# A change to a kernel

A Trainium2 kernel in raw Bass. Each change is traced through the code before it is run; then its result is given, and at the end why.

## The reference

~~~python
import numpy as np
import jax
import jax.numpy as jnp
def _softmax(x, axis=-1):
    return jax.nn.softmax(x, axis=axis)
def _gelu(x):
    return jax.nn.gelu(x, approximate=True)
def _silu(x):
    return jax.nn.silu(x)
def _sigmoid(x):
    return jax.nn.sigmoid(x)
def _layernorm(x, axis=-1, eps=1e-05):
    m = jnp.mean(x, axis=axis, keepdims=True)
    v = jnp.var(x, axis=axis, keepdims=True)
    return (x - m) / jnp.sqrt(v + eps)
def _scatter_add(tgt, idx, src, axis=0):
    return tgt.at[idx].add(src)
def _segment_sum(src, seg, n):
    return jax.ops.segment_sum(src, seg, n)
kernel_name = 'mk_recurrent_d1_jaxref_r8_8d5eb6'
def setup_inputs(seed: int=0):
    np.random.seed(seed)
    _w = jnp.asarray
    def _L0_attn_setup():
        import jax, jax.numpy as jnp
        import numpy as np
        H = 512
        D_IN = 1024
        N = 16
        K = 4
        R = 32
        EPS = 1e-06
        def rms_forward(x, eps=EPS):
            xf = x.astype(jnp.float32)
            var = jnp.mean(xf * xf, axis=-1, keepdims=True)
            return (xf * jax.lax.rsqrt(var + eps)).astype(x.dtype)
        key = jax.random.key(seed)
        ks = jax.random.split(key, 10)
        s = 0.02
        hidden_states = jax.random.normal(ks[0], (2, 128, H), dtype=jnp.float32)
        W_in = jax.random.normal(ks[1], (2 * D_IN, H), dtype=jnp.float32) * s
        conv_w = jax.random.normal(ks[2], (D_IN, K), dtype=jnp.float32) * 0.2
        conv_b = jax.random.normal(ks[3], (D_IN,), dtype=jnp.float32) * 0.02
        W_x = jax.random.normal(ks[4], (R + 2 * N, D_IN), dtype=jnp.float32) * s
        W_dt = jax.random.normal(ks[5], (D_IN, R), dtype=jnp.float32) * s
        b_dt = jax.random.normal(ks[6], (D_IN,), dtype=jnp.float32) * 0.02
        A_log = jnp.log(jnp.broadcast_to(jnp.arange(1, N + 1, dtype=jnp.float32)[None, :], (D_IN, N)))
        D = jnp.ones((D_IN,), dtype=jnp.float32)
        W_out = jax.random.normal(ks[7], (H, D_IN), dtype=jnp.float32) * s
        return {'hidden_states': hidden_states, 'W_in': W_in, 'conv_w': conv_w, 'conv_b': conv_b, 'W_x': W_x, 'W_dt': W_dt, 'b_dt': b_dt, 'A_log': A_log, 'D': D, 'W_out': W_out}
    _L0_attn_in = _L0_attn_setup()
    def _L0_ffn_setup():
        import jax, jax.numpy as jnp
        import numpy as np
        TOP_K = 2
        key = jax.random.key(seed)
        k1, k2, k3 = jax.random.split(key, 3)
        B, S, H, O, E = (32, 1, 512, 512, 8)
        x = jax.random.normal(k1, (B, S, H), dtype=jnp.float32)
        gate_w = jax.random.normal(k2, (H, E), dtype=jnp.float32) * 0.02
        expert_w = jax.random.normal(k3, (E, H, O), dtype=jnp.float32) * 0.02
        return {'x': x, 'gate_w': gate_w, 'expert_w': expert_w}
    _L0_ffn_in = _L0_ffn_setup()
    _d = {'L0_attn_hidden_states': _L0_attn_in['hidden_states'], 'L0_attn_W_in': _L0_attn_in['W_in'], 'L0_attn_conv_w': _L0_attn_in['conv_w'], 'L0_attn_conv_b': _L0_attn_in['conv_b'], 'L0_attn_W_x': _L0_attn_in['W_x'], 'L0_attn_W_dt': _L0_attn_in['W_dt'], 'L0_attn_b_dt': _L0_attn_in['b_dt'], 'L0_attn_A_log': _L0_attn_in['A_log'], 'L0_attn_D': _L0_attn_in['D'], 'L0_attn_W_out': _L0_attn_in['W_out'], 'L0_ffn_gate_w': _L0_ffn_in['gate_w'], 'L0_ffn_expert_w': _L0_ffn_in['expert_w']}
    _x0 = _d['L0_attn_hidden_states']
    _d['L0_attn_hidden_states'] = jax.random.normal(jax.random.fold_in(jax.random.key(seed), 1), (2, 1024, 512), dtype=_x0.dtype)
    del _x0
    return _d
def reference(L0_attn_hidden_states, L0_attn_W_in, L0_attn_conv_w, L0_attn_conv_b, L0_attn_W_x, L0_attn_W_dt, L0_attn_b_dt, L0_attn_A_log, L0_attn_D, L0_attn_W_out, L0_ffn_gate_w, L0_ffn_expert_w):
    def _L0_attn_ref(hidden_states, W_in, conv_w, conv_b, W_x, W_dt, b_dt, A_log, D, W_out):
        import jax, jax.numpy as jnp
        import numpy as np
        H = 512
        D_IN = 1024
        N = 16
        K = 4
        R = 32
        EPS = 1e-06
        def rms_forward(x, eps=EPS):
            xf = x.astype(jnp.float32)
            var = jnp.mean(xf * xf, axis=-1, keepdims=True)
            return (xf * jax.lax.rsqrt(var + eps)).astype(x.dtype)
        b, L, _ = hidden_states.shape
        proj = hidden_states @ W_in.T
        x, gate = (proj[..., :D_IN], proj[..., D_IN:])
        xpad = jnp.pad(x, ((0, 0), (K - 1, 0), (0, 0)))
        xc = conv_b
        for j in range(K):
            xc = xc + conv_w[:, j] * xpad[:, j:j + L, :]
        x = jax.nn.silu(xc)
        ssm = x @ W_x.T
        ts, Bm, Cm = (ssm[..., :R], ssm[..., R:R + N], ssm[..., R + N:])
        ts = rms_forward(ts)
        Bm = rms_forward(Bm)
        Cm = rms_forward(Cm)
        dt = jax.nn.softplus(ts @ W_dt.T + b_dt)
        A = -jnp.exp(A_log.astype(jnp.float32))
        def step(state, inp):
            dt_t, B_t, C_t, u_t = inp
            dA = jnp.exp(dt_t[..., None] * A)
            state = state * dA + (dt_t * u_t)[..., None] * B_t[:, None, :]
            y = jnp.einsum('bdn,bn->bd', state, C_t)
            return (state, y)
        init = jnp.zeros((b, D_IN, N), dtype=jnp.float32)
        xs = (dt.transpose(1, 0, 2), Bm.transpose(1, 0, 2), Cm.transpose(1, 0, 2), x.transpose(1, 0, 2))
        _, ys = jax.lax.scan(step, init, xs)
        y = ys.transpose(1, 0, 2) + x * D
        y = y * jax.nn.silu(gate)
        return y @ W_out.T
    def _L0_ffn_ref(x, gate_w, expert_w):
        import jax, jax.numpy as jnp
        import numpy as np
        TOP_K = 2
        E = expert_w.shape[0]
        gate_logits = jnp.einsum('bsh,he->bse', x, gate_w)
        top_vals, top_idx = jax.lax.top_k(gate_logits, TOP_K)
        probs = jax.nn.softmax(top_vals, axis=-1)
        onehot = jax.nn.one_hot(top_idx, E, dtype=x.dtype)
        w_e = jnp.einsum('bsk,bske->bse', probs, onehot)
        expert_out = jnp.einsum('bsh,eho->bseo', x, expert_w)
        out = jnp.einsum('bseo,bse->bso', expert_out, w_e)
        return out
    x = L0_attn_hidden_states
    xn = _layernorm(x, axis=-1)
    s = _L0_attn_ref(xn, L0_attn_W_in, L0_attn_conv_w, L0_attn_conv_b, L0_attn_W_x, L0_attn_W_dt, L0_attn_b_dt, L0_attn_A_log, L0_attn_D, L0_attn_W_out)
    g = _silu(_L0_ffn_ref(xn, L0_ffn_gate_w, L0_ffn_expert_w))
    x = x + s * g
    return x
_drawn_inputs = setup_inputs
def setup_inputs(seed=0):
    import zlib
    import numpy as np
    out = dict(_drawn_inputs(seed))
    spreads = {'L0_attn_D': (1.0, 0.6)}
    factors = {'L0_attn_W_in': 5.904,
     'L0_attn_conv_w': 5.01,
     'L0_attn_conv_b': 8.0,
     'L0_attn_W_x': 5.56,
     'L0_attn_W_dt': 8.0,
     'L0_attn_b_dt': 8.0,
     'L0_attn_A_log': 8.0,
     'L0_attn_W_out': 5.007,
     'L0_ffn_gate_w': 5.901,
     'L0_ffn_expert_w': 5.058}
    for name, (base, spread) in spreads.items():
        noise = np.random.default_rng([zlib.crc32(name.encode()), seed]).standard_normal(out[name].shape)
        drawn = base * np.exp(spread * noise) if base else spread * noise
        out[name] = jnp.asarray(drawn.astype(out[name].dtype))
    for name, factor in factors.items():
        out[name] = (out[name] * factor).astype(out[name].dtype)
    return out
~~~

## The kernel

This version passes the check below. Parts that the changes do not touch are left out, as marked.

~~~python
from contextlib import ExitStack
import concourse.bass as bass
from concourse import mybir
F32 = mybir.dt.float32
I32 = mybir.dt.int32
ALU = mybir.AluOpType
ACT = mybir.ActivationFunctionType
AX_X = mybir.AxisListType.X
P = 128
BATCH, SEQ, H = 2, 1024, 512
D_IN, N, K, R, E = 1024, 16, 4, 32, 8
TOK = BATCH * SEQ
TC = 512
NCH = TOK // TC
PER_ROW = SEQ // TC
NT = D_IN // P
HK = H // P
TT = TC // P
NG = 4
NQ = N // NG
CH = P // NG
NR = P // CH
UNITS = NR * NQ
# ... lines 24 to 29 stand in the diff
RING = 4
LAST_NORMS = 12
VECTOR_TURNS = (7, 8, 9)
WARM = 26
REP = 16 * NR
RT = SEQ // P
SLOTS = 2 * RT + E - 1
ROWS = SLOTS * P
CONSTS = 2 * P + SLOTS + RT + P + BATCH * (E + 1)
FOUR_QUADS = (4, 6, 20, 22)
POOL_QUADS = {n: (0, 1, 2, 3) if n in FOUR_QUADS else (0, 1, 2) for n in range(TILES) if 2 <= n % (PER_ROW * NT) < 14}
POOL_QUADS[15], POOL_QUADS[30] = (0, 1), (0,)
# ... lines 42 to 48 stand in the diff
    return sum(j not in VECTOR_TURNS for j in range(k))
def vector_turns(k):
    return k - act_turns(k)
def pe_log(k):
    return 2 <= k < TILES and k not in VECTOR_LOG
def pe_logs(k):
    return sum(pe_log(j) for j in range(k))
def slots_at(c, t):
    return SLOT_STEPS[c // PER_ROW].get(NT * (c % PER_ROW) + t, (None, None))
def early_x(c, t):
    return EARLY_X.get(t) if c < NCH - 1 else None
def late_x(c, t):
    return LATE_X.get(t) if c < NCH - 1 else None
def pool_pairs(m):
    return sum(on_pool(k) for k in range(m))
def on_pool(m):
    return m % NQ in POOL_QUADS.get(m // NQ, ())
def dve_pairs(m):
    return m - pool_pairs(m)
def kept_states(m):
    c, rest = divmod(m, NQ * NT)
    kept = 2 * NQ * NT * ((c + 1) // 2)
    return kept + (2 * rest if c % PER_ROW < PER_ROW - 1 else 0)
def scan_moe(nc, x, wx_in, wg_in, wdt_in, wxp, wring, gate_w, means, a_log, conv_w, conv_b, d_skip,
             token_ids, route_consts, bc_dram, rep_rows, xn_rows, xnT_rows, order, slot_rows, s_rows, out):
    with ExitStack() as ctx:
# ... lines 75 to 78 left out
        def sem(name):
            return ctx.enter_context(nc.semaphore(name))
        xnT = sb("xnT", 2, HK, TC)
        w_out = sb("w_out", NT, H)
        drive = sb("drive", RING, NR, TC)
        rep = sb("rep", 2, NR, 2, TC)
# ... lines 85 to 91 left out
        xy = sb("xy", 2, NT, TC)
        gate = sb("gate", TC)
        moe = sb("moe", TT, H)
        b_all, c_all = sb("b_all", NQ, TC), sb("c_all", NQ, TC)
# ... lines 96 to 106 left out
        state = sb("state", NT * UNITS)
        a_neg = sb("a_neg", NT * UNITS)
        cw, cb, dsk = sb("cw", NT * K), sb("cb", NT), sb("dsk", NT)
        ident = sb("ident", P)
        stack = sb("stack", CH)
        diag = sb("diag", P)
# ... lines 113 to 129 left out
        beats = drive[:, RING - 1, 0:2, :].rearrange("p r (t f e) -> p (r t) f e", f=E, e=E)
        consts = spare[3][:, 0:CONSTS]
        before, ones, slot_no = consts[:, 0:P], consts[:, P:2 * P], consts[:, 2 * P:2 * P + SLOTS]
# ... lines 133 to 140 left out
        x_w = drive[:, 0:2, :, :].rearrange("p s r t -> p (s r) t")
        later_xnT = xy[:, 1, :, :].rearrange("p (c k) t -> p c k t", k=HK)
        pair_buf = [x_slot[:, 0, :], xT_slot[:, :, :].rearrange("p k m -> p (k m)"), y_slot[:, :], res[:, :]]
        sc = ps("sc_ps", NR, TC)
        y_ps, x_ps, dt_ps, f_ps = ps("y_ps", TC), ps("x_ps", TC), ps("dt_ps", TC), ps("f_ps", TC)
        pos, count = f_ps[:, 0:P], f_ps[:, P:P + BATCH * E]
        tiles, tile1 = (f_ps[:, lo:lo + BATCH * (E + 1)].rearrange("p (b e) -> p b e", e=E + 1) for lo in (160, 192))
# ... lines 148 to 152 left out
        def x_bank(j):
            return (x_ps[:, :], sc[:, 2, :], sc[:, 3, :])[j % 3] if j < NT else x_ps[:, :]
        def padded(j):
            if j >= NT or j % 3 == 0:
                return x_pad[:, :]
            return drive[:, 1 + j % 3, 0:2, :].rearrange("p r t -> p (r t)")[:, 0:TC + K - 1]
        def first_rows(c, i):
            return moe[:, i, :] if c < NCH - 1 else xy[:, 0, i, :]
        def second_rows(c, i):
            return pair_buf[i] if c < NCH - 1 else xy[:, 0, TT + i, :]
        def out_bank(c, i):
            if c < NCH - 1:
                return x_ps[:, :] if i % 2 == 0 else f_ps[:, :]
            return (x_ps[:, :], dt_ps[:, :], f_ps[:, :], sc[:, 0, :])[i]
        def gate_bank(c, t):
            return x_ps if t == NT - 1 and c < NCH - 1 else dt_ps
        def ssm_bank(c):
            return dt_ps if c == 0 else x_ps
        def mean_bank(c):
            return x_ps if c == 0 else dt_ps
        def residual(c, i):
            return w_ring[:, 1, i, :] if c < NCH - 1 else xnT[:, 0, i, :]
        def turn_bank(k):
            return (sc[:, 0, :], sc[:, 1, :], y_ps[:, :], f_ps[:, :])[k % 4]
        def turned(k):
            c, j = divmod(k, TT)
# ... lines 179 to 195 left out
        s_b = [sem(f"s_b{q}") for q in range(NQ)]
        s_c = [sem(f"s_c{q}") for q in range(NQ)]
# ... lines 198 to 205 left out
        a_exp, a_ok = sem("a_exp"), sem("a_ok")
        dve_link, act_link = sem("dve_link"), sem("act_link")
        ln_v, ln_r = sem("ln_v"), sem("ln_r")
        xn_ok = sem("xn_ok")
        tr_mm, tr_ev, tr_dv = sem("tr_mm"), sem("tr_ev"), sem("tr_dv")
        rs_ok = sem("rs_ok")
        lgT_mm, lgT_ok, lg_mm = sem("lgT_mm"), sem("lgT_ok"), sem("lg_mm")
        lg_d, lg_e = sem("lg_d"), sem("lg_e")
        pick_ok, pos_mm = sem("pick_ok"), sem("pos_mm")
        slot_ok, prob_ok = sem("slot_ok"), sem("prob_ok")
        tok_zero = sem("tok_zero")
        s_zero, s_xn = sem("s_zero"), sem("s_xn")
        s_scat, s_list = [sem(f"s_scat{b}") for b in range(BATCH)], sem("s_list")
        s_gx = [sem(f"s_gx{s}") for s in range(2)]
        xt_mm, xt_ev = sem("xt_mm"), sem("xt_ev")
# ... lines 221 to 227 stand in the diff
        g_mm, g_ok = sem("g_mm"), sem("g_ok")
        ssm_mm, sq_ok, mean_mm = sem("ssm_mm"), sem("sq_ok"), sem("mean_mm")
        ssm_r, dtin_ok = sem("ssm_r"), sem("dtin_ok")
# ... lines 231 to 237 stand in the diff
        low_ok, high_ok, pool_ok = sem("low_ok"), sem("high_ok"), sem("pool_ok")
        sum_ok = sem("sum_ok")
        gated = sem("gated")
        f_mm, f_ev = sem("f_mm"), sem("f_ev")
        moe_ok = sem("moe_ok")
        o_mm, o_mul, o_add = sem("o_mm"), sem("o_mul"), sem("o_add")
        kept_mul, last_add = sem("kept_mul"), sem("last_add")
        x_t = x.rearrange("(n p) h -> n p h", p=P)
        out_t = out.rearrange("(n p) h -> n p h", p=P)
        w_rows = wring.rearrange("e p k m -> (e p) k m")
        block = ctx.enter_context(nc.Block())
        def column(t, q, r):
            return t * UNITS + q * NR + r
        def low_done(eng, m):
            if on_pool(m):
# ... lines 253 to 261 left out
        def _(sp):
# ... lines 263 to 266 left out
            for dst, src in ((a_neg[:, :], a_log), (w_ssm[:, :, :], wxp), (w_gate, gate_w),
                             (cw[:, :], conv_w), (cb[:, :], conv_b), (dsk[:, :], d_skip),
# ... lines 269 to 312 left out
            def spread(k):
                sp.wait_ge(s_dtu, 16 * (k + 1))
                if k >= 2:
                    sp.wait_ge(decay_ok, UNITS * (k - 1))
                    drives_done(sp, NQ * (k - 1))
                for r in range(NR):
# ... lines 319 to 324 left out
            def spread_rows(c, q, k, dst, done):
                rows = bc_dram[c, k:k + N, :].rearrange("(o g q) t -> q o g t", o=1, q=NQ)[q]
                sp.dma_start(dst[:, q, :], rows.broadcast_to([CH, NG, TC])).then_inc(done[q], 16)
            def spread_b(c, q):
                if q == 0:
                    sp.wait_ge(s_bc0, 16 * (c + 1))
                if c:
                    drives_done(sp, NQ * (NT * c - 1) + q + 1)
                spread_rows(c, q, 0, b_all, s_b)
            def spread_c(c, q):
                if c:
                    m = NQ * (NT * c - 1) + q
# ... lines 337 to 346 left out
            def load_kept(c):
                b = c // PER_ROW
# ... lines 349 to 351 left out
            def load_residual(c):
# ... lines 353 to 357 left out
                if c % PER_ROW:
# ... lines 359 to 366 left out
            for q in range(1, NQ):
# ... lines 368 to 370 left out
            for n in range(TILES):
                c, t = divmod(n, NT)
                b, even = c // PER_ROW, c % PER_ROW == 0
# ... lines 374 to 383 left out
                if chunk_end:
                    store_rows(c + 1)
                    for q in range(NQ - 1):
# ... lines 387 to 410 left out
                if chunk_end:
                    spread_b(c + 1, NQ - 1)
# ... lines 413 to 430 left out
        def _(pool):
            pool.memset(ident_i[:, :], 0.0).then_inc(id_zero, 1)
            pool.wait_ge(id_zero, 1)
            pool.affine_select(out=ident[:, :], in_=ident_i[:, :], compare_op=ALU.not_equal, fill=1.0, base=0,
                               pattern=[[-1, P]], channel_multiplier=1).then_inc(id_ok, 1)
            pool.memset(slot_tok[:, :], 0).then_inc(tok_zero, 1)
            def put_in_order(b, lo, hi):
                for k in range(RT * b + lo, RT * b + hi):
# ... lines 439 to 456 left out
            def gather_after(b, j):
                if j is None:
                    return
                if j == 0:
                    if b:
                        pool.wait_ge(comb_ok, TT * (PER_ROW * b - 1) + 1)
# ... lines 463 to 466 left out
            def gather_pairs(c, lo, hi):
                b = c // PER_ROW
                if lo == 0:
                    pool.wait_ge(s_ys, 16 * SLOTS * (b + 1))
                if lo == 0 and c < NCH - 1:
                    pool.wait_ge(s_keep, 16 * TT * (b + 1))
                    pool.wait_ge(comb_ok, TT * c)
                elif lo == 0:
                    pool.wait_ge(o_mm, TT * c)
                for i in range(lo, hi):
# ... lines 477 to 482 left out
            def drives(m):
                n, q = divmod(m, NQ)
                if n >= TILES:
                    return
                c, t = divmod(n, NT)
                if m >= RING:
                    pool.wait_ge(sum_ok, m - RING + 1)
# ... lines 490 to 493 left out
                pool.tensor_tensor(drive[:, m % RING, :, :], rep[:, n % 2, :, 1, :],
                                   b_all[:, q:q + 1, :].broadcast_to([P, NR, TC]), ALU.mult).then_inc(drive_ok, 1)
            def low_products(m):
                n, q = divmod(m, NQ)
                if not on_pool(m):
                    return
                c, t = divmod(n, NT)
                pool.wait_ge(scan_ok, NR * m + 2)
                if c % PER_ROW < PER_ROW - 1:
# ... lines 503 to 505 left out
                pool.tensor_tensor(drive[:, m % RING, 0:2, :], drive[:, m % RING, 0:2, :],
                                   c_all[:, q:q + 1, :].broadcast_to([P, 2, TC]), ALU.mult).then_inc(pool_ok, 1)
            def combine(c, lo, hi):
                for k in range(TT * c + lo, TT * c + hi):
                    i = k - TT * c
                    pool.wait_ge(scaled, 2 * (k + 1))
                    pool.tensor_tensor(moe[:, i, :], moe[:, i, :], pair_buf[i], ALU.add).then_inc(comb_ok, 1)
            def multiply_kept(c, lo, hi):
                b = c // PER_ROW
                pool.wait_ge(s_s, 16 * (b + 1))
                for i in range(lo, hi):
                    pool.wait_ge(moe_ok, TT * c + i + 1)
                    pool.tensor_tensor(moe[:, i, :], w_ring[:, 0, i, :], moe[:, i, :], ALU.mult).then_inc(kept_mul, 1)
            def add_residual(c, i):
                b = c // PER_ROW
                if c % PER_ROW:
# ... lines 522 to 525 left out
                pool.tensor_tensor(moe[:, i, :], moe[:, i, :], residual(c, i), ALU.add).then_inc(o_add, 1)
            pool.wait_ge(rs_ok, 1)
            pool.wait_ge(xn_ok, TT)
            for k in range(TT, LAST_NORMS):
                pool.tensor_scalar(x_in[:, k, :], x_in[:, k, :], mv[:, k, 0:1], nr[:, k:k + 1],
                                   ALU.subtract, ALU.mult).then_inc(xn_ok, 1)
# ... lines 532 to 534 left out
            for h in range(2):
                pool.wait_ge(s_rep[0][h], REP // 2)
                pool.tensor_tensor(drive[:, 0, 2 * h:2 * h + 2, :], rep[:, 0, 2 * h:2 * h + 2, 1, :],
                                   b_all[:, 0:1, :].broadcast_to([P, 2, TC]), ALU.mult).then_inc(drive_ok if h else first_half, 1)
            drives(1)
            for n in range(TILES):
                c, t = divmod(n, NT)
                b, even = c // PER_ROW, c % PER_ROW == 0
# ... lines 543 to 546 left out
                drives(NQ * n + 2)
                low_products(NQ * n)
# ... lines 549 to 556 left out
                drives(NQ * n + 3)
                low_products(NQ * n + 1)
# ... lines 559 to 569 left out
                if chunk_end:
                    low_products(NQ * n + 2)
                drives(NQ * n + 4)
                if chunk_end:
                    low_products(NQ * n + 3)
                else:
                    low_products(NQ * n + 2)
# ... lines 577 to 585 left out
                drives(NQ * n + 5)
                if not chunk_end:
                    low_products(NQ * n + 3)
# ... lines 589 to 598 left out
        def _(act):
# ... lines 600 to 607 left out
            def copy_transposed(tiles):
                for k in tiles:
                    act.wait_ge(tr_mm, k + 1)
                    act.copy(*turned(k)).then_inc(tr_ev, 1)
            def copy_x(j):
                c, t = divmod(j, NT)
# ... lines 614 to 617 left out
                pad = halo[:, t, :] if c % PER_ROW else no_halo[:, :]
                act.activation(padded(j)[:, 0:K - 1], pad, ACT.Copy).then_inc(pad_ok, 1)
                act.wait_ge(x_mm, j + 1)
                act.copy(padded(j)[:, K - 1:], x_bank(j)).then_inc(x_ev, 1)
                act.wait_ge(pad_ok, j + 1)
                act.wait_ge(x_ev, j + 1)
                act.activation(x_bank(j), padded(j)[:, 0:TC], ACT.Identity, scale=cw[:, t * K:t * K + 1],
                               bias=cb[:, t:t + 1]).then_inc(tap_ok, 1)
                act.activation(halo[:, t, :], padded(j)[:, TC:TC + K - 1], ACT.Copy).then_inc(halo_ok, 1)
            def silu_x(j):
                c, t = divmod(j, NT)
                act.wait_ge(conv_ok, j + 1)
                act.activation(xy[:, c % 2, t, :], xy[:, c % 2, t, :], ACT.Silu).then_inc(x_ok, 1)
            act.wait_ge(ln_v, 1)
            link(act.activation(nl[:, 0:TT], nv[:, 0:TT], ACT.Ln))
            act.activation(nr[:, 0:TT], nl[:, 0:TT], ACT.Exp, scale=-0.5).then_inc(ln_r, 1)
# ... lines 634 to 640 left out
            act.activation(nr[:, TT:], nl[:, TT:], ACT.Exp, scale=-0.5).then_inc(ln_r, 1)
# ... lines 642 to 651 left out
            def exponent(k):
                act.wait_ge(dt_mm, k + 1)
                if k:
                    act.wait_ge(dt_ok, k)
                act.activation(t_e[:, :], dt_ps[:, :], ACT.Abs).then_inc(abs_ok, 1)
                act.wait_ge(abs_ok, k + 1)
                act.activation(t_e[:, :], t_e[:, :], ACT.Exp, scale=-1.0).then_inc(exp_ok, 1)
                if pe_log(k):
                    act.activation(dt_ps[:, :], dt_ps[:, :], ACT.Relu).then_inc(relu_ok, 1)
            def logarithm(k):
                act.wait_ge(exp_ok, k + 1)
                act.activation(t_w[:, :], t_e[:, :], ACT.Identity, bias=1.0).then_inc(w_ok, 1)
                act.activation(t_l[:, :], t_e[:, :], ACT.Ln, bias=1.0).then_inc(ln_ok, 1)
                if pe_log(k):
                    act.wait_ge(w_ok, k + 1 + pe_logs(k))
                    act.activation(t_w[:, :], t_w[:, :], ACT.Identity, scale=-1.0, bias=1.0).then_inc(w_ok, 1)
            def softplus(k):
                exponent(k)
                logarithm(k)
            def keep_dt(k):
# ... lines 672 to 678 stand in the diff
                if c % PER_ROW == PER_ROW - 1:
                    return
                lo = column(t, q, 2 * h)
                if h == 0 and on_pool(m):
                    last = drive[:, m % RING, 0:2, TC - 1]
                else:
                    last = sc[:, 2 * h:2 * h + 2, TC - 1]
                act.activation(state[:, lo:lo + 2], last, ACT.Copy).then_inc(state_ok, 1)
            def decays(m, h):
                n, q = divmod(m, NQ)
                if n >= TILES:
                    return
                t = n % NT
                if m:
                    if h:
                        act.wait_ge(high_ok, m)
                    elif on_pool(m - 1):
                        act.wait_ge(scan_ok, NR * (m - 1) + 2)
# ... lines 697 to 699 left out
                    if (m - 1) // (NQ * NT) % PER_ROW < PER_ROW - 1:
# ... lines 701 to 703 left out
                for r in (2 * h, 2 * h + 1):
                    lo = column(t, q, r)
                    act.activation(sc[:, r, :], rep[:, n % 2, r, 0, :], ACT.Exp,
                                   scale=a_neg[:, lo:lo + 1]).then_inc(decay_ok, 1)
            def copy_slot_T(b, j):
# ... lines 709 to 714 left out
                if b and j == 0:
                    act.wait_ge(comb_ok, TT * (PER_ROW * b - 1) + 2)
                act.copy(xT_slot[:, :, :], f_ps[:, :].rearrange("p (k t) -> p k t", k=HK)).then_inc(xt_ev, 1)
            def copy_slot_y(b, j):
# ... lines 719 to 724 left out
                if b and j == 0:
                    act.wait_ge(comb_ok, TT * (PER_ROW * b - 1) + 3)
                act.copy(y_slot[:, :], f_ps[:, :]).then_inc(f_ev, 1)
            def store_slot(b, j):
                if j is None:
                    return
                m = SLOTS * b + j
                act.wait_ge(f_ev, m + 1)
                act.dma_start(slot_rows[b][P * j:P * (j + 1), :], y_slot[:, :]).then_inc(s_ys, 16)
            def copy_out(c, i):
                act.wait_ge(o_mm, TT * c + i + 1)
                if c:
                    act.wait_ge(s_out[i], 16 * c)
                act.copy(moe[:, i, :], x_ps[:, :]).then_inc(s_ev, 1)
            def store_out(c, i):
                b = c // PER_ROW
                act.wait_ge(s_ev, TT * b + i + 1)
                act.dma_start(s_rows[b][P * i:P * (i + 1), :], moe[:, i, :]).then_inc(s_keep, 16)
# ... lines 743 to 755 stand in the diff
                if n:
                    act.wait_ge(gated, n)
                act.activation(gate[:, :], gate_bank(c, t)[:, :], ACT.Silu).then_inc(g_ok, 1)
            def scale_pairs(c, lo, hi):
                if c == 0 and lo == 0:
                    act.wait_ge(prob_ok, 1)
                for i in range(lo, hi):
                    k = TT * c + i
                    act.wait_ge(s_pair[i], 16 * 2 * (c + 1))
                    for rows, prob in ((first_rows(c, i), p1), (second_rows(c, i), p2)):
                        act.activation(rows, rows, ACT.Copy, scale=prob[:, k:k + 1]).then_inc(scaled, 1)
            def silu_moe(c, lo, hi):
                if c < NCH - 1:
                    act.wait_ge(comb_ok, TT * c + hi)
                    rows = moe[:, lo:hi, :]
                else:
                    act.wait_ge(comb_last, hi)
                    rows = xy[:, 0, lo:hi, :]
                act.activation(rows, rows, ACT.Silu).then_inc(moe_ok, hi - lo)
            def rms(c):
                act.wait_ge(ssm_mm, c + 1)
                if c:
                    act.wait_ge(dt_ok, NT * c)
                act.activation(t_e[0:SSM, :], ssm_bank(c)[0:SSM, :], ACT.Square).then_inc(sq_ok, 1)
            def rms_root(c):
                act.wait_ge(mean_mm, c + 1)
                link(act.activation(t_w[0:SSM, :], mean_bank(c)[0:SSM, :], ACT.Ln, bias=eps[0:SSM, 0:1]))
                act.activation(t_w[0:SSM, :], t_w[0:SSM, :], ACT.Exp, scale=-0.5).then_inc(ssm_r, 1)
# ... lines 784 to 789 left out
            act.copy(logit_T[:, :], f_ps[:, :]).then_inc(lgT_ok, 1)
# ... lines 791 to 798 left out
            for n in range(TILES):
                c, t = divmod(n, NT)
                m = NQ * n
                b, even = c // PER_ROW, c % PER_ROW == 0
                first_slot, second_slot = slots_at(c, t)
                left_slot = slots_at((n - 1) // NT, (n - 1) % NT)[1] if n else None
                early, late, left = early_x(c, t), late_x(c, t), late_x(c, t - 1)
                chunk_end = t == NT - 1 and c < NCH - 1
                rms_tile = t == NT - 2 and c < NCH - 1
                if n:
                    decays(m, 1)
                if chunk_end:
                    softplus(n + 1)
                elif t < NT - 1:
                    keep_dt(n + 1)
                if (c and even and t == 1) or (not even and t == NT - 1):
                    scale_pairs(c - 1, 2, TT)
# ... lines 816 to 822 stand in the diff
                if not even and t in (1, 2):
                    store_out(c - 1, 2 * t - 1)
                decays(m + 1, 0)
                if chunk_end:
                    keep_dt(n + 1)
                    keep_rows(n + 1)
# ... lines 829 to 834 stand in the diff
                if left is not None:
                    silu_x(NT * (c + 1) + left)
                if early is not None:
                    silu_x(NT * (c + 1) + early)
                silu_gate(n)
                if c and even and t == 1:
                    silu_moe(c - 1, 0, TT)
                act.preload_act_table_set(LNEXP)
                decays(m + 2, 1)
                if not even and t == NT - 1:
                    act.preload_act_table_set(SILU)
                    silu_moe(c - 1, 0, TT)
                    act.preload_act_table_set(LNEXP)
                copy_slot_y(b, first_slot)
                if late is not None:
                    copy_x(NT * (c + 1) + late)
# ... lines 851 to 872 left out
        def _(dve):
# ... lines 874 to 878 left out
            def newton(v, r, t):
                link(dve.tensor_tensor(t, v, r, ALU.mult))
                link(dve.tensor_tensor(t, t, r, ALU.mult))
                link(dve.tensor_scalar(t, t, -0.5, 1.5, ALU.mult, ALU.add))
                link(dve.tensor_tensor(r, r, t, ALU.mult))
# ... lines 884 to 895 left out
            def variances(lo, hi):
                dve.wait_ge(dve_link, links[0])
                for k in range(lo, hi):
# ... lines 899 to 901 left out
                dve.tensor_scalar(nv[:, lo:hi], mv[:, lo:hi, 1], LN_EPS, None, ALU.add).then_inc(ln_v, 1)
            def normalise(tiles):
                for k in tiles:
                    dve.tensor_scalar(x_in[:, k, :], x_in[:, k, :], mv[:, k, 0:1], nr[:, k:k + 1],
                                      ALU.subtract, ALU.mult).then_inc(xn_ok, 1)
            def roots(count, lo, hi):
                dve.wait_ge(ln_r, count)
                newton(nv[:, lo:hi], nr[:, lo:hi], nt_[:, lo:hi])
# ... lines 910 to 914 left out
            link(dve.tensor_reduce(stack[:, :], ident[:, :].rearrange("p (c g) -> p c g", g=NG), AX_X, ALU.add))
            dve.sem_inc(stack_ok, 1)
            per_chunk, per_row, by_expert = "p (c j) e -> p c j e", "p (b j) e -> p b j e", "p (b e j) -> p b j e"
            def route_ranks():
                dve.wait_ge(lg_mm, 1)
                link(dve.tensor_copy(logit[:, :, :].rearrange(per_chunk, j=TT),
                                     y_ps[:, :].rearrange("p (j c f) -> p c j f", c=NCH, f=CH)[:, :, :, 0:E]))
# ... lines 922 to 932 left out
                link(dve.tensor_reduce(rank[:, :, :].rearrange("p t e -> p (t e)"),
                                       beats.rearrange("p t f e -> p (t f) e"), AX_X, ALU.add))
                ranks = rank[:, :, :].rearrange(per_row, j=RT)
                link(dve.tensor_scalar(both.rearrange(by_expert, e=E, j=RT), ranks, 2.0, None, ALU.is_le))
                link(dve.tensor_tensor_scan(so_far, goes_on, both, 0.0, ALU.mult, ALU.add))
# ... lines 938 to 943 left out
            def route_rows():
# ... lines 945 to 948 left out
                link(dve.tensor_reduce(tiles[:, :, 1:], over.rearrange("p (b e) j -> p b e j", e=E), AX_X, ALU.add))
                for to in (tile0, tile1):
                    dve.tensor_tensor_scan(to.rearrange("p b e -> p (b e)"), row_on, tiles.rearrange("p b e -> p (b e)"), 0.0,
                                           ALU.mult, ALU.add).then_inc(dve_link, 1)
                    links[0] += 1
                dve.wait_ge(dve_link, links[0])
                for b in range(BATCH):
                    part = pos.rearrange("p (b e j) -> p b e j", e=E, j=RT)[:, b, :, :]
                    link(dve.tensor_tensor(row_of.rearrange("p (b e j) -> p b e j", e=E, j=RT)[:, b, :, :], part,
                                           tile0[:, b, 0:E].rearrange("p (e o) -> p e o", o=1).broadcast_to([P, E, RT]), ALU.add))
# ... lines 959 to 963 left out
                link(dve.tensor_tensor(sel, picks, row_of.rearrange("p (o s) -> p o s", o=1).broadcast_to([P, 2, P]), ALU.mult))
                dve.tensor_reduce(row_ps.rearrange("p (g j) -> p g j", j=RT), sel.rearrange("p k (b e j) -> p (k b) j e", b=BATCH, j=RT), AX_X, ALU.add).then_inc(dve_link, 1)
                dve.tensor_reduce(e_no, past.rearrange("p b j e -> p (b j) e"), AX_X, ALU.add).then_inc(dve_link, 1)
                links[0] += 2
                dve.wait_ge(dve_link, links[0])
                dve.tensor_scalar(rows[:, :], row_ps, float(P), None, ALU.mult).then_inc(dve_link, 1)
                dve.tensor_scalar(e_row[:, :], e_no, float(P), None, ALU.mult).then_inc(dve_link, 1)
# ... lines 971 to 973 left out
            def route_weights():
                dve.wait_ge(lg_e, 1)
                link(dve.tensor_tensor(sel, picks, weight.rearrange("p (o s) -> p o s", o=1).broadcast_to([P, 2, P]), ALU.mult))
                link(dve.tensor_reduce(e_both.rearrange("p k (b j) -> p (k b) j", j=RT), sel.rearrange("p k (b e j) -> p (k b) j e", b=BATCH, j=RT),
                                       AX_X, ALU.add))
                link(dve.tensor_reduce(r1, e_both.rearrange("p k t -> p t k"), AX_X, ALU.add))
                link(dve.reciprocal(r1, r1))
                link(dve.tensor_tensor(p1[:, :], e1, r1, ALU.mult))
                dve.tensor_tensor(p2[:, :], e2, r1, ALU.mult).then_inc(prob_ok, 1)
            def convolve(j):
                c, t = divmod(j, NT)
# ... lines 985 to 990 left out
                for k in range(1, K):
                    tap = dve.scalar_tensor_tensor(out=x_bank(j) if k < K - 1 else xy[:, c % 2, t, :], in0=padded(j)[:, k:k + TC],
                                                   scalar=cw[:, t * K + k:t * K + k + 1], in1=x_bank(j),
                                                   op0=ALU.mult, op1=ALU.add)
# ... lines 995 to 1000 left out
            dve.tensor_scalar(a_neg[:, :], a_neg[:, :], -1.0, None, ALU.mult).then_inc(a_ok, 1)
# ... lines 1002 to 1007 left out
            roots(2, TT, NCH * TT)
            dve.sem_inc(rs_ok, 1)
            for t in range(3, NT):
                convolve(t)
            dve.wait_ge(xn_ok, LAST_NORMS)
            normalise(range(LAST_NORMS, NCH * TT))
            for k in VECTOR_TURNS:
                dve.wait_ge(tr_mm, k + 1)
                dve.tensor_copy(*turned(k)).then_inc(tr_dv, 1)
            def times_x(k):
                c, t = divmod(k, NT)
                if pe_log(k):
                    dve.wait_ge(log_mm, pe_logs(k + 1))
                else:
                    dve.wait_ge(sp_ok, k + 1 - pe_logs(k))
# ... lines 1023 to 1028 stand in the diff
                link(dve.scalar_tensor_tensor(out=dt_ps[:, :], in0=dt_ps[:, :], scalar=0.0, in1=t_e[:, :],
                                              op0=ALU.max, op1=ALU.add))
                link(dve.scalar_tensor_tensor(out=dt_ps[:, :], in0=t_w[:, :], scalar=-1.0, in1=dt_ps[:, :],
                                              op0=ALU.add, op1=ALU.subtract))
                dve.tensor_tensor(dt_ps[:, :], t_l[:, :], dt_ps[:, :], ALU.subtract).then_inc(sp_ok, 1)
                times_x(k)
            def scans(m, h):
                n, q = divmod(m, NQ)
                c, t = divmod(n, NT)
                if m == 0 and h == 0:
                    dve.wait_ge(first_half, 1)
                elif m == 0 or h == 0:
                    drives_done(dve, m + 1)
# ... lines 1042 to 1053 stand in the diff
                c, t = divmod(n, NT)
                dve.wait_ge(scan_ok, NR * m + 2 * h + 2)
                if t == 0:
                    dve.wait_ge(s_c[q], 16 * (c + 1))
                dve.tensor_tensor(drive[:, m % RING, 2 * h:2 * h + 2, :], sc[:, 2 * h:2 * h + 2, :],
                                  c_all[:, q:q + 1, :].broadcast_to([P, 2, TC]),
                                  ALU.mult).then_inc(high_ok if h else low_ok, 1)
            def low(m):
                scans(m, 0)
                if not on_pool(m):
                    products(m, 0)
            def high(m):
                scans(m, 1)
                products(m, 1)
            def gate_tile(n):
                c, t = divmod(n, NT)
                dve.wait_ge(sum_ok, NQ * (n + 1))
                dve.wait_ge(g_ok, n + 1)
                dve.tensor_tensor(xy[:, c % 2, t, :], y_ps[:, :], gate[:, :], ALU.mult).then_inc(gated, 1)
            def combine_last(lo, hi):
                c = NCH - 1
                for i in range(lo, hi):
                    k = TT * c + i
                    dve.wait_ge(scaled, 2 * (k + 1))
                    dve.tensor_tensor(first_rows(c, i), first_rows(c, i), second_rows(c, i), ALU.add).then_inc(comb_last, 1)
            def out_tile(c, i):
# ... lines 1080 to 1082 left out
                dve.tensor_tensor(first_rows(c, i), out_bank(c, i), first_rows(c, i), ALU.mult).then_inc(o_mul, 1)
            def add_residual_last(i):
                c = NCH - 1
                dve.wait_ge(o_mul, TT * (c // PER_ROW) + i + 1)
                dve.wait_ge(s_res[c], 16)
                dve.tensor_tensor(first_rows(c, i), first_rows(c, i), residual(c, i), ALU.add).then_inc(last_add, 1)
            def rms(c):
                dve.wait_ge(ssm_r, c + 1)
                r, mean, tmp = t_w[0:SSM, :], mean_bank(c)[0:SSM, :], t_l[0:SSM, :]
                link(dve.scalar_tensor_tensor(out=mean, in0=mean, scalar=RMS_EPS, in1=r, op0=ALU.add, op1=ALU.mult))
                link(dve.tensor_tensor(mean, mean, r, ALU.mult))
                link(dve.scalar_tensor_tensor(out=tmp, in0=mean, scalar=-3.0, in1=r, op0=ALU.add, op1=ALU.mult))
# ... lines 1095 to 1097 left out
                dve.scalar_tensor_tensor(out=dt_in[0:SSM, :], in0=tmp, scalar=-0.5, in1=ssm_bank(c)[0:SSM, :],
                                         op0=ALU.mult, op1=ALU.mult).then_inc(dtin_ok, 1)
# ... lines 1100 to 1108 left out
            for n in range(TILES):
                c, t = divmod(n, NT)
                m = NQ * n
# ... lines 1112 to 1114 left out
                even = c % PER_ROW == 0
# ... lines 1116 to 1157 left out
        def _(pe):
            pe.wait_ge(id_ok, 1)
            def transposes(tiles):
                for k in tiles:
# ... lines 1162 to 1164 left out
                    for h in range(HK):
                        last = pe.transpose(turn_bank(k)[:, P * h:P * (h + 1)], x_in[:, k, P * h:P * (h + 1)],
                                            ident[:, :])
# ... lines 1168 to 1174 left out
            def turn_logits():
                pe.wait_ge(lgT_ok, 1)
                for j in range(TT):
                    last = pe.transpose(y_ps[:, P * j:P * (j + 1)], logit_T[:, P * j:P * (j + 1)], ident[:, :])
# ... lines 1179 to 1185 left out
            def project_x(j, w):
                c, t = divmod(j, NT)
# ... lines 1188 to 1191 left out
            def next_x(j):
                c, t = divmod(j, NT)
# ... lines 1194 to 1197 left out
                if t == 0:
# ... lines 1199 to 1201 left out
                    if c >= 2 and c % PER_ROW == 0:
                        pe.wait_ge(s_ev, TT * (c // PER_ROW))
                    elif c >= 2:
                        pe.wait_ge(o_mul, TT * (c // PER_ROW))
                project_x(j, lambda h: w_x[:, h, :])
            def add_ssm(c, t):
                pe.wait_ge(x_ok, NT * c + t + 1)
                mm = pe.matmul(ssm_bank(c)[0:SSM, :], w_ssm[:, t, :], xy[:, c % 2, t, :], start=(t == 0), stop=(t == NT - 1))
# ... lines 1210 to 1215 left out
            def step_sizes(k):
                c, t = divmod(k, NT)
                if t == 0:
                    pe.wait_ge(dtin_ok, c + 1)
                if k:
                    pe.wait_ge(dt_ok, k)
                    pe.wait_ge(dt_cp, k)
# ... lines 1223 to 1225 left out
                pe.matmul(dt_ps[:, :], w_dt[:, t, :], dt_in[:, :], start=True, stop=True).then_inc(dt_mm, 1)
            def add_log(k):
# ... lines 1228 to 1232 left out
                pe.matmul(dt_ps[:, :], ident[:, :], t_e[:, :], start=False, stop=False, skip_group_check=True)
                pe.matmul(dt_ps[:, :], ident[:, :], t_w[:, :], start=False, stop=False, skip_group_check=True)
                pe.matmul(dt_ps[:, :], ident[:, :], t_l[:, :], start=False, stop=True, skip_group_check=True).then_inc(log_mm, 1)
            def gate_in(n):
                c, t = divmod(n, NT)
# ... lines 1238 to 1242 left out
                else:
                    pe.wait_ge(dt_ok, min(n + 2, TILES))
                    pe.wait_ge(dt_cp, min(n + 2, TILES))
# ... lines 1246 to 1249 left out
            def turn_slot(b, j):
# ... lines 1251 to 1255 left out
                    pe.wait_ge(f_ev, m)
                if b and j == 0:
                    pe.wait_ge(o_mul, TT * b)
                for h in range(HK):
                    last = pe.transpose(f_ps[:, P * h:P * (h + 1)], x_slot[:, m % 2, P * h:P * (h + 1)], ident[:, :])
                last.then_inc(xt_mm, 1)
            def expert(b, j):
                if j is None:
                    return
                m = SLOTS * b + j
                loads = ((SLOTS + 1) // 2 if j % 2 == 0 else SLOTS // 2) * b + j // 2 + 1
                pe.wait_ge(s_wr[j % 2], 16 * loads)
                pe.wait_ge(xt_ev, m + 1)
                for h in range(HK):
                    last = pe.matmul(f_ps[:, :], xT_slot[:, h, :], w_ring[:, j % 2, h, :],
# ... lines 1271 to 1287 stand in the diff
                if k == 0:
                    pe.wait_ge(s_wo, 16 * 2)
                pe.wait_ge(gated, NT * c + hi)
                if c % PER_ROW == 0 and lo == 0:
                    if i == 0:
                        pe.wait_ge(g_ok, NT * (c + 1))
                    else:
                        pe.wait_ge(s_ev, TT * b + i)
                elif c % PER_ROW and c < NCH - 1:
                    if i == 0:
                        pe.wait_ge(g_ok, NT * (c + 1))
                    elif i == 1:
                        pe.wait_ge(f_ev, SLOTS * (b + 1))
                    else:
                        pe.wait_ge(o_mul, TT * b + i - 1)
                elif c == NCH - 1 and lo == 0:
# ... lines 1304 to 1311 left out
                bank = x_ps[:, :] if c % PER_ROW == 0 else out_bank(c, i)
                for t in range(lo, hi):
                    last = pe.matmul(bank, xy[:, c % 2, t, P * i:P * (i + 1)], w_out[:, t, :],
# ... lines 1315 to 1317 left out
            for _ in range(WARM):
                pe.matmul(y_ps[:, 0:P], ident[:, :], ident[:, :], start=True, stop=True)
# ... lines 1320 to 1346 left out
            for n in range(TILES):
                c, t = divmod(n, NT)
                m = NQ * n
                b, even = c // PER_ROW, c % PER_ROW == 0
# ... lines 1351 to 1362 left out
                skip(n)
# ... lines 1364 to 1415 left out
def kernel(**inputs):
# ... lines 1417 to 1428 left out
    for lo, count in ((0, R), (R, N), (R + N, N)):
        mean_w[lo:lo + count, lo:lo + count] = 1.0 / count
# ... lines 1431 to 1440 left out
    arrays = {
# ... lines 1442 to 1449 left out
        "a_log": v["A_log"].reshape(NT, NR, CH, NG, NQ).transpose(2, 3, 0, 4, 1).reshape(P, NT * UNITS),
# ... lines 1451 to 1471 left out
~~~

## The check

Each version is built for the chip and then run in the instruction-level simulator with its race detector on. The run must end, and the outputs must be finite and agree with the reference within bounds. A version can fail by a data race, a semaphore race, a deadlock, NaN or inf, wrong values, a read of memory that it has not written, or a refusal by the build. The simulator fills memory that was never written with NaN and refuses most reads of bytes that still belong to an earlier tile.

## Change 1, to the kernel above

~~~diff
--- before.py
+++ after.py
@@ -24,6 +24,7 @@
 SSM = R + 2 * N
 ONES_ROW = 64
 RMS_EPS, LN_EPS = 1e-6, 1e-5
+RESET = 1e27
 LNEXP, SILU = "natural_log_exp_and_others", "silu_and_others"
 TILES = NCH * NT
 QUADS = NQ * TILES
@@ -42,7 +43,7 @@
 SLOT_STEPS = ({2: (0, 1), 3: (2, 3), 4: (4, 5), 5: (6, 7), 6: (8, 9), 7: (10, 11), 8: (12, None), 9: (13, 14), 10: (15, 16), 11: (17, 18), 12: (19, 20), 13: (21, 22)},
               {2: (None, 0), 3: (1, 2), 4: (3, 4), 5: (5, 6), 6: (7, 8), 7: (9, 10), 8: (11, 12), 9: (13, 14), 10: (15, 16), 11: (17, 18), 12: (19, 20), 13: (21, 22)})
 LATE_PUTS = [(2, 0), (2, 2), (11, 2), (12, 0), (12, 2), (13, 0), (13, 2), (13, 3)]
-VECTOR_LOG = (0, 1, 2, 3, 4, 5, 7, 8, 10, 11, 12, 16, 17, 18, 19, 21, 23, 24, 26, 27, 28, 29, 31)
+VECTOR_LOG = (0, 1, 4, 5, 7, 8, 10, 11, 12, 18, 21, 23, 24, 26, 27)
 EARLY_X = {3: 1, 4: 3, 5: 5, 6: 7}
 LATE_X = {2: 0, 3: 2, 4: 4, 5: 6}
 def act_turns(k):
@@ -221,7 +222,7 @@
         s_ys = sem("s_ys")
         s_pair = [sem(f"s_pair{i}") for i in range(TT)]
         scaled, comb_ok, comb_last = sem("scaled"), sem("comb_ok"), sem("comb_last")
-        diag_ok, skip_mm = sem("diag_ok"), sem("skip_mm")
+        diag_ok, skip_ok = sem("diag_ok"), sem("skip_ok")
         x_mm, x_ev = sem("x_mm"), sem("x_ev")
         pad_ok, tap_ok, halo_ok = sem("pad_ok"), sem("tap_ok"), sem("halo_ok")
         conv_ok, x_ok = sem("conv_ok"), sem("x_ok")
@@ -231,7 +232,7 @@
         dt_mm = sem("dt_mm")
         abs_ok, exp_ok, ln_ok = sem("abs_ok"), sem("exp_ok"), sem("ln_ok")
         relu_ok, w_ok, log_mm = sem("relu_ok"), sem("w_ok"), sem("log_mm")
-        sp_ok, dt_ok, dt_cp = sem("sp_ok"), sem("dt_ok"), sem("dt_cp")
+        sp_ok, dt_ok, dt_cp, reset_ok = sem("sp_ok"), sem("dt_ok"), sem("dt_cp"), sem("reset_ok")
         decay_ok, drive_ok, scan_ok = sem("decay_ok"), sem("drive_ok"), sem("scan_ok")
         state_ok = sem("state_ok")
         first_half = sem("first_half")
@@ -672,7 +673,8 @@
                 act.wait_ge(dt_ok, k + 1)
                 if k:
                     act.wait_ge(s_dtu, 16 * k)
-                act.copy(dt, dt_ps[:, :]).then_inc(dt_cp, 1)
+                skip = 0 if k // NT % PER_ROW else 1
+                act.copy(dt[:, skip:], dt_ps[:, skip:]).then_inc(dt_cp, 1)
             def keep_states(m, h):
                 n, q = divmod(m, NQ)
                 c, t = divmod(n, NT)
@@ -743,13 +745,18 @@
             def keep_rows(k):
                 act.wait_ge(dt_cp, k + 1)
                 act.wait_ge(dt_ok, k + 1)
+                act.wait_ge(reset_ok, k // (PER_ROW * NT) + 1)
                 if k >= 2:
                     rep_landed(act, k - 2)
                 act.dma_start(rep_rows[k % 2], dtu[:, :, :].rearrange("p k t -> p (k t)")).then_inc(s_dtu, 16)
-            def diagonal(n):
-                if n:
-                    act.wait_ge(skip_mm, n)
-                act.activation(diag[:, :], ident[:, :], ACT.Copy, scale=dsk[:, n % NT:n % NT + 1]).then_inc(diag_ok, 1)
+            def diagonal():
+                act.activation(diag[:, :], ident[:, :], ACT.Copy, scale=dsk[:, 0:1]).then_inc(diag_ok, 1)
+            def skip(n):
+                if n == 0:
+                    return
+                c, t = divmod(n, NT)
+                act.wait_ge(gated, n)
+                act.activation(y_ps[:, :], xy[:, c % 2, t, :], ACT.Copy, scale=dsk[:, t:t + 1]).then_inc(skip_ok, 1)
             def silu_gate(n):
                 c, t = divmod(n, NT)
                 act.wait_ge(g_mm, n + 1)
@@ -816,7 +823,8 @@
                 copy_slot_y(b, left_slot)
                 if not even and t in (1, 2):
                     copy_out(c - 1, 2 * t - 1)
-                diagonal(n)
+                if n == 0:
+                    diagonal()
                 if t < NT - 1:
                     keep_rows(n + 1)
                 store_slot(b, left_slot)
@@ -829,6 +837,7 @@
                 if early is not None:
                     copy_x(NT * (c + 1) + early)
                 decays(m + 1, 1)
+                skip(n)
                 copy_slot_T(b, first_slot)
                 decays(m + 2, 0)
                 act.preload_act_table_set(SILU)
@@ -1023,6 +1032,8 @@
                 dve.wait_ge(x_ok, k + 1)
                 if k:
                     dve.wait_ge(s_dtu, 16 * k)
+                if t == 0 and c % PER_ROW == 0:
+                    dve.memset(dt[:, 0:1], RESET).then_inc(reset_ok, 1)
                 dve.tensor_tensor(u, dt_ps[:, :], xy[:, c % 2, t, :], ALU.mult).then_inc(dt_ok, 1)
             def step_sizes(k):
                 dve.wait_ge(ln_ok, k + 1)
@@ -1042,12 +1053,19 @@
                 follows = c % PER_ROW > 0
                 if follows:
                     dve.wait_ge(state_ok, kept_states(m - NQ * NT) + h + 1)
+                if not follows:
+                    pair = sc[:, 2 * h:2 * h + 2, :].rearrange("p r t -> p (r t)")
+                    drives = drive[:, m % RING, 2 * h:2 * h + 2, :].rearrange("p r t -> p (r t)")
+                    dve.wait_ge(decay_ok, NR * m + 2 * h + 2)
+                    dve.tensor_tensor_scan(drives if h == 0 and on_pool(m) else pair, pair, drives, 0.0,
+                                           ALU.mult, ALU.add).then_inc(scan_ok, 2)
+                    return
                 for r in (2 * h, 2 * h + 1):
                     lo = column(t, q, r)
                     to = drive[:, m % RING, r, :] if h == 0 and on_pool(m) else sc[:, r, :]
                     dve.wait_ge(decay_ok, NR * m + r + 1)
                     dve.tensor_tensor_scan(to, sc[:, r, :], drive[:, m % RING, r, :],
-                                           state[:, lo:lo + 1] if follows else 0.0,
+                                           state[:, lo:lo + 1],
                                            ALU.mult, ALU.add).then_inc(scan_ok, 1)
             def products(m, h):
                 n, q = divmod(m, NQ)
@@ -1271,17 +1289,17 @@
                                      start=(h == 0), stop=(h == HK - 1))
                 last.then_inc(f_mm, 1)
             def skip(n):
-                c, t = divmod(n, NT)
-                pe.wait_ge(diag_ok, n + 1)
                 if n:
-                    pe.wait_ge(gated, n)
-                pe.matmul(y_ps[:, :], diag[:, :], xy[:, c % 2, t, :], start=True, stop=False).then_inc(skip_mm, 1)
+                    pe.wait_ge(skip_ok, n)
+                    return
+                pe.wait_ge(diag_ok, 1)
+                pe.matmul(y_ps[:, :], diag[:, :], xy[:, 0, 0, :], start=True, stop=False)
             def sums(m):
                 low_done(pe, m)
                 pe.wait_ge(high_ok, m + 1)
                 for r in range(NR):
                     last = pe.matmul(y_ps[CH * r:CH * (r + 1), :], stack[:, :], drive[:, m % RING, r, :],
-                                     start=False, stop=(m % NQ == NQ - 1))
+                                     start=False, stop=(m % NQ == NQ - 1), skip_group_check=m >= NQ)
                 last.then_inc(sum_ok, 1)
             def out_tile(c, i, lo=0, hi=NT):
                 k, b = TT * c + i, c // PER_ROW
~~~

### Trace

1. The hunks in order.
 - `RESET = 1e27` is a new constant.
 - `VECTOR_LOG` loses 2, 3, 16, 17, 19, 22-type entries down to 15 names; tiles 2, 3, 16, 17, 19, 28, 29, 31 become `pe_log`.
 - `skip_mm` becomes `skip_ok`; `reset_ok` is new.
 - `keep_dt` skips column 0 of `dt` in even chunks.
 - `keep_rows` waits on `reset_ok`. `diagonal` runs once. A new ACT `skip(n)` writes `y_ps`.
 - The ACT loop calls `diagonal` at n=0 and `skip(n)` after `decays(m + 1, 1)`.
 - DVE memsets `dt[:,0:1]` in `times_x`.
 - `scans` joins two rows into one 1024-long scan where a chunk starts a batch row.
 - PE `skip` is a matmul only at n=0; `sums` gets `skip_group_check`.
 Correction of the list: 22 was not in the old tuple; the eight named tiles are the whole difference.

2. Does the joined scan give the same numbers? It runs over `pair`, [P, 1024], with initial 0.0. Element 0 is decay*0 + drive, as before. Element 512 is decay*(last of row r) + drive, so it needs decay exactly 0 there. The decay is `ACT.Exp` of rep dt times `a_neg`, and dt column 0 is 1e27. `A_log` is 8*log(1..16), so |a| lies from 1 to about 4.3e9; the product lies between -1e27 and -4.3e36, finite in fp32, and Exp of it is 0. Segment two starts from 0*finite + drive. `u` is `dt_ps * xy`, not `dt`, so the drive at column 0 keeps its real step size. Values agree.

3. Is column 0 equal to 1e27 for every even-chunk tile? The memset runs at k=0 and k=16. `keep_dt` uses `skip = 0 if k // NT % PER_ROW else 1`: k=0..7 and 16..23 copy from column 1, k=8..15 and 24..31 copy all. So column 0 holds RESET through k=7, is real for 8..15 (where `follows` is true and the old per-row scan with state runs), and is reset at 16. The two conditions match.

4. Can the memset race? At k=16 DVE has passed `dve.wait_ge(s_dtu, 16 * k)`, the full count of DMA 15, which ACT issued after `dt_cp` 16. So the earlier copy and the DMA read are both over. The DMA of k=0 waits `reset_ok` 1, that of k=16 waits 2 (16 // 16 + 1). At k=8 ACT overwrites column 0 having already seen `reset_ok` 1. Memset and `copy(dt[:, 1:])` touch different columns. The initial call that stores tile 0 is on lines left out.

5. Are the scan's counts right? `decays` increments once per row in order (m,0), (m,1), so after half h the value is 4m+2h+2, exactly the new wait. `then_inc(scan_ok, 2)` keeps totals; consumers wait `NR*m + 2` and `NR*m + 2*h + 2`. Larger increments on a compute instruction already stand in `then_inc(moe_ok, hi - lo)`. Operands: one PSUM input (`pair`) and one SBUF input. Banks `2h`, `2h+1` are adjacent, and `products` already reads such a pair in one instruction. Output over `pair` or over `drives` is the same elementwise in-place form as before. `drives` is a local name inside `scans`; `drives_done` is another name. The early return skips only the row loop.

6. Does ACT-written `y_ps` survive accumulation? The Trainium skill's PSUM page says ScalarE writes neither set nor clear the written bits, and a matmul without `first_mm` adds where the bit is set. PE `skip(0)` is a start=True matmul over 128 partitions and 512 columns, so all bits of the bank are set. Later `sums` use start=False; the printed matmuls and transposes with other starts into `y_ps` (WARM, `turn_logits`, `turn_bank`) belong to the preamble. So tiles 1..31 add onto D*x. `add_log` already relies on the same thing after Relu in `dt_ps`. The closed group is covered by `skip_group_check=m >= NQ`.

7. Ordering of ACT `skip(n)`. WAR: `gated` n means `gate_tile(n-1)` has read `y_ps` and itself waited `sum_ok` 4n, so PE is finished too. RAW to PE: `skip_ok` reaches n after `skip(n)`, since n=0 does not count; PE waits n. The read of `xy[:, c % 2, t, :]`: ACT wrote it in `silu_x`. Same-engine order alone is not completion, but `keep_dt(n)` earlier made ACT wait `dt_ok` n+1, and DVE waited `x_ok` n+1 before that product. `gate_tile(n)` overwrites this tile only after `sum_ok` 4(n+1), which follows `skip_ok`. `Copy` with a `dsk` pointer scale was used by `diagonal`, and Copy is in every table set.

8. Can the new ACT wait deadlock? Previously PE `skip(n)` waited for `diagonal(n)`, which stood after `keep_dt(n+1)` and the slot and output copies, so those must be servable by PE before `skip(n)`. Newly between them are, among others, `keep_rows`, `decays(m+1, 0)`, `decays(m+1, 1)` and `copy_x(early)`. The decays need DVE's `high(m)` and the low half of m; neither needs `sums(m)`. The drives they use, m and m+1, need `sum_ok` at most m-2, from the tile before. `gated` n needs `g_ok` n, from tile n-1. `copy_x(early)` needs `x_mm`; whether PE issues that projection ahead of `skip(n)` is on lines left out. Likewise, DVE must reach `gate_tile(n-1)` before `low(m+2)`; the old `silu_gate(n)`, which waited `gated` before `decays(m+2, 1)`, already bounds it to no later than just after `low(m+2)`. Nothing printed forms a cycle.

9. New `pe_log` tiles. `sp_ok` waits `k+1-pe_logs(k)` and `log_mm` waits `pe_logs(k+1)`, both derived from the tuple. `w_ok` at k=2: first Identity gives 3, second waits 3 and makes 4; at k=3 the target is 4+1=5, reached by its first Identity. `t_e` and `t_w` are reused only after `dt_ok` k. Tile 16 is a first: a chunk-start tile on the PE path. ACT `softplus(16)` contains both the Relu and the second `w`. But `keep_dt(16)` in tile 15 precedes `skip(15)`, so `add_log(16)` has to precede PE's `skip(15)`. For ordinary tiles that order was already forced by `diagonal`; the call for a chunk end is not printed. The earlier `rms(2)` use of `t_w` and `t_l` is ordered through `dtin_ok` and `dt_mm`.

10. Weighing. Arithmetic, counts, banks and written bits all close on printed lines. The riskiest access is ACT's write of `y_ps` between accumulations, closed by `act.wait_ge(gated, n)` and `pe.wait_ge(skip_ok, n)`. The remaining doubt is a queue cycle around `skip(n)` involving the projection that `copy_x(early)` waits for or `add_log(16)`, whose call sites are hidden. The forecast is a pass, with deadlock as the next candidate.

Verdict before the run: it passes the check (chance of passing: 77 in 100).

### Result

The version passed the check. It also gave the right result on a Trainium2 chip.

## Why change 1 passed

A near version produced NaN or inf:

~~~text
NonfiniteError: dt.float32@rep_set:[[8192, 128], [1, 512]]_scaled_and_biased has 96 nonfinite elements, 0.146484375%
~~~

From that version to this one:

~~~diff
--- before.py
+++ after.py
@@ -25,5 +25,5 @@
 ONES_ROW = 64
 RMS_EPS, LN_EPS = 1e-6, 1e-5
-RESET = 1e34
+RESET = 1e27
 LNEXP, SILU = "natural_log_exp_and_others", "silu_and_others"
 TILES = NCH * NT
~~~

The joined scan runs through 1024 columns of `pair`, so the second row starts from zero only if its column 0 decay is exactly 0. `dve.memset(dt[:, 0:1], RESET)` provides that: `decays` computes `ACT.Exp` of `rep` times `scale=a_neg`. `A_log` is 8·log(1..16), so |a| runs from 1 to 16^8 ≈ 4.3e9. With `RESET = 1e27` the products lie between -1e27 and about -4.3e36: finite in fp32, and Exp gives 0. The drive uses `u`, formed from `dt_ps`, so RESET never enters it.

The near version's 1e34 overflows once |a| exceeds about 3.4e4, that is from n = 4 upward. The `a_log` transpose puts n = 4g+q+1 on the partitions of group g. For q = 0 these are 1, 5, 9, 13, and three of four groups overflow: 96 partitions, one column each, matching 96 of 65536 elements (0.146484375%). The message names `scaled_and_biased`, the value before the function; q = 0, which `decays` reaches first, is the likely place; q = 1 and 2 give the same count.

The deciding rule, a finite scaled input, comes from the message. The Trainium skill's ScalarE page says Exp maps −Inf to 0, so the chip might have computed the near version correctly; not run.

The trace in hindsight. The forecast was right. Step 2 decided it: it formed RESET times the largest |a|, 4.3e36, and found it finite, which is the margin the near version's 1e34 breaks. Step 8 says that `diagonal(n)` stood after `keep_dt(n+1)`; at a chunk end that is false, since there `keep_dt(n + 1)` comes after `decays(m + 1, 0)`, a case that step 9 takes up. Step 1 corrected its own slip over 22. Step 10 ranked the ACT write of `y_ps` as riskiest, while the near run points at step 2's product; both were closed on printed lines. Steps 4, 8 and 9 left call sites open on left-out lines: the store of tile 0, `copy_x(early)` against PE's projection, `gate_tile(n-1)` against `low(m+2)`, and `add_log(16)` against `skip(15)`. The pass settles in the simulator that none of these deadlocks or races, and the chip gave the right result.

To carry over. When a large sentinel forces an exponential to zero so that scans can be joined, multiply it by the smallest and largest scale the inputs give: the product must be negative enough for Exp to be 0 and still finite in fp32.
